# A change to a kernel

A Trainium2 kernel in Tile. Each change is traced through the code before it is run; then its result is given, and at the end why.

## The inputs

From the reference program:

~~~python
kernel_name = 'mk_gnn_resnorm_d1_gnn_r8_3df9fb'
_drawn_inputs = setup_inputs
def setup_inputs(seed: int=0):
    np.random.seed(seed)
    _w = jnp.asarray
    def _rec_inputs():
        import jax
        import jax.numpy as jnp
        _gk = jax.random.key(seed)
        x = -0.0006008 + 1.001 * jax.random.normal(jax.random.fold_in(_gk, 1), (6250, 128), jnp.float32)
        src = jax.random.randint(jax.random.fold_in(_gk, 2), (100000,), 0, 6250, jnp.int32)
        dst = jax.random.randint(jax.random.fold_in(_gk, 3), (100000,), 0, 6250, jnp.int32)
        _o = jnp.argsort(dst, stable=True)
        src = src[_o]
        dst = dst[_o]
        edge_attr_128 = 0.000167468 + 1.0002 * jax.random.normal(jax.random.fold_in(_gk, 11), (100000, 128), jnp.float32)
        return (x, src, dst, edge_attr_128)
    x, src, dst, edge_attr_128 = _rec_inputs()
    def _L0_gnn_setup():
        import jax, jax.numpy as jnp
        import numpy as np
        N_NODES = 2500
        N_EDGES = 40000
        D = 128
        LN_EPS = 1e-05
        key = jax.random.key(seed)
        k1, k2, k3, k4 = jax.random.split(key, 4)
        x = jax.random.normal(k1, (N_NODES, D), dtype=jnp.float32)
        edge_index = jax.random.randint(k2, (2, N_EDGES), 0, N_NODES, dtype=jnp.int64)
        edge_attr = jax.random.normal(k3, (N_EDGES, D), dtype=jnp.float32)
        W = jax.random.normal(k4, (3 * D, D), dtype=jnp.float32) / np.sqrt(3 * D)
        b = jnp.zeros((D,), dtype=jnp.float32)
        gamma = jnp.ones((D,), dtype=jnp.float32)
        beta = jnp.zeros((D,), dtype=jnp.float32)
        return {'x': x, 'edge_index': edge_index, 'edge_attr': edge_attr, 'W': W, 'b': b, 'gamma': gamma, 'beta': beta}
    _L0_gnn_all = _L0_gnn_setup()
    _L0_gnn_in = {k: v for k, v in _L0_gnn_all.items() if k in ('W', 'b', 'gamma', 'beta')}
    del _L0_gnn_all
    return {'x': x, 'src': src, 'dst': dst, 'edge_attr_128': edge_attr_128, 'L0_gnn_W': _L0_gnn_in['W'], 'L0_gnn_b': _L0_gnn_in['b'], 'L0_gnn_gamma': _L0_gnn_in['gamma'], 'L0_gnn_beta': _L0_gnn_in['beta']}
def setup_inputs(seed=0):
    import zlib
    import numpy as np
    out = dict(_drawn_inputs(seed))
    spreads = {'L0_gnn_b': (0.0, 0.1), 'L0_gnn_gamma': (1.0, 0.2), 'L0_gnn_beta': (0.0, 0.1)}
    factors = {}
    for name, (base, spread) in spreads.items():
        noise = np.random.default_rng([zlib.crc32(name.encode()), seed]).standard_normal(out[name].shape)
        drawn = base * np.exp(spread * noise) if base else spread * noise
        out[name] = jnp.asarray(drawn.astype(out[name].dtype))
    for name, factor in factors.items():
        out[name] = (out[name] * factor).astype(out[name].dtype)
    return out
~~~

## The kernel

This version passes the check below. Parts that the changes do not touch are left out, as marked.

~~~python
from contextlib import ExitStack
import concourse.bass as bass
import concourse.tile as tile
from concourse import mybir
from concourse._compat import with_exitstack
from concourse.masks import make_identity
F32 = mybir.dt.float32
BF16 = mybir.dt.bfloat16
F16 = mybir.dt.float16
I32 = mybir.dt.int32
AF = mybir.ActivationFunctionType
ALU = mybir.AluOpType
AX = mybir.AxisListType
P = 128
D = 128
LN_EPS = 1e-5
N = 6250
E = 100000
TILES = 782
LAST = E - (TILES - 1) * P
NB, BN = 50, 125
RUN = 8
PLACE_SLOTS = 7
NPAD = 6400
PT = 4
WN = 42
TABLES = [(0, 512), (0, 1536), (0, NPAD)]
PIECES = 196
DIRECT = 3
# ... lines 30 to 36 stand in the diff
          (80, 2, 128, [40, 40]),
          (78, 2, 128, [39, 29, 10])]
FULL = 68
UNITS = ((0, 3), (6, 9), (12, 15), (18, 21))
HALVES = tuple(p for u in UNITS for p in u)
EARLY = 19
TMAX = 44
BY_PE = 4
FN = 2
LAST_Y = 6
PG = 7
PG_AT = 192
XG = 4
ROW = 132
# ... lines 51 to 53 left out
def first_tiles():
    out = [0]
    for n, _, _, _ in SPLITS:
        out.append(out[-1] + n)
    assert out[-1] == TILES
    return out
def dram_ap(t, offset, ap):
    return bass.AP(tensor=t.tensor, offset=t.offset + offset, ap=ap)
def col_bc(t, n):
    return t.unsqueeze(2).to_broadcast([t.shape[0], t.shape[1], n])
def row_bc(t, n):
    return t.unsqueeze(1).to_broadcast([t.shape[0], n, t.shape[1]])
def flat(t):
    return t.rearrange("p t d -> p (t d)")
FO = 4
READY = {"u": 13.5, "x": 25.5, "pool": 24.5}
RANK = {"O": -1.5, "T": 0.4, "U": -3.2, "S": 0.3, "K": 4.4, "Q": 6.1, "R": -2.7, "V": 4.1, "C":
# ... lines 71 to 77 left out
    def __init__(self, engine, weight, lag, after, rank, takes=(), gives=(), ready=0.0):
        self.engine, self.weight, self.lag, self.after = engine, weight, lag, after
# ... lines 80 to 94 left out
def last_steps(old, units, halves, n):
    steps = {}
    first = len(old) + len(units)
# ... lines 98 to 193 left out
def in_order(steps):
    free = {e: 0.0 for e in ("PE", "DVE", "ACT", "SP")}
# ... lines 196 to 202 left out
    def at(r):
# ... lines 204 to 230 left out
    while todo:
# ... lines 232 to 242 left out
        pick = None
        for found in best.values():
            t0 = min(found)[0]
            rank, t, key = min((r, t, k) for t, r, k in found if t <= t0 + LOOK)
            if pick is None or t < pick[0]:
                pick = (t, key)
# ... lines 249 to 252 left out
        free[step.engine] = end[key]
        out.append(key)
    return sorted(out, key=lambda k: start[k]), start, bank
def fast_path(ctx, tc, io, bad_d):
    nc = tc.nc
    first_tile = first_tiles()
    const = ctx.enter_context(tc.tile_pool(name="const", bufs=1))
    dram = ctx.enter_context(tc.tile_pool(name="dram", bufs=1, space=bass.MemoryType.DRAM))
    psum = ctx.enter_context(tc.tile_pool(name="psum", bufs=1, space=bass.MemoryType.PSUM))
# ... lines 262 to 268 left out
    sorted_d = [dram.tile([NB * k * P + 2 * (n - k) * P, ROW], F32, name=f"sorted{s}")
                for s, (n, k, _, _) in enumerate(SPLITS)]
    tabs = ctx.enter_context(tc.tile_pool(name="tabs", bufs=1))
    place_pool = ctx.enter_context(tc.tile_pool(name="place", bufs=1))
    edge = ctx.enter_context(tc.tile_pool(name="edge", bufs=2))
    early = ExitStack()
    setup = early.enter_context(tc.tile_pool(name="setup", bufs=1))
    proj_pool = early.enter_context(tc.tile_pool(name="proj", bufs=2))
    xT_of = {}
    def load_x(g, k, queue=nc.sync):
        xT = proj_pool.tile([P, XG * P], F32, name="xT", bufs=3)
        n = min(XG * P, (NPAD, TABLES[1][1])[k] - g * XG * P)
        queue.dma_start(xT[:, :n], io[("xT", "xN")[k]][:, g * XG * P:g * XG * P + n])
        xT_of[g, k] = xT
    n0 = SPLITS[0][3][0]
    b_bc = const.tile([P, D], F32, name="b_bc")
    gamma_row = const.tile([1, D], F32, name="gamma_row")
    gamma_bc = const.tile([P, D], F32, name="gamma_bc")
    beta_bc = const.tile([P, D], F32, name="beta_bc")
    w3 = const.tile([P, 3, D], F32, name="w3")
    w_in = io["W"].rearrange("(k p) d -> p k d", p=P)
# ... lines 290 to 297 stand in the diff
    order = ExitStack()
    order.enter_context(tc.manual_schedule(engines={
        mybir.EngineType.Activation, mybir.EngineType.SP}))
    nc.scalar.dma_start(w3[:, 1, :], w_in[:, 1, :])
    nc.sync.dma_start(gamma_row, dram_ap(io["gamma"], 0, [[0, 1], [1, D]]))
# ... lines 303 to 312 stand in the diff
            nc.scalar.dma_start(t, dram_ap(v, 0, [[0, P], [1, D]]))
    iota_i = const.tile([P, P], I32, name="iota_i")
    nc.gpsimd.iota(iota_i, pattern=[[1, P]], base=0, channel_multiplier=0)
    part_i = const.tile([P, 1], I32, name="part_i")
    nc.gpsimd.iota(part_i, pattern=[[1, 1]], base=0, channel_multiplier=1)
    ident = const.tile([P, P], F32, name="ident")
    make_identity(nc, ident)
    row_i = setup.tile([2, P], I32, name="row_i")
    nc.gpsimd.iota(row_i, pattern=[[0, P]], base=0, channel_multiplier=1)
    second_row = const.tile([2, P], BF16, name="second_row")
    nc.gpsimd.tensor_copy(second_row, row_i)
    minus_h = const.tile([P, P], BF16, name="minus_h")
    nc.gpsimd.tensor_scalar(minus_h, ident, -1.0, None, op0=ALU.mult)
    ones_h = const.tile([P, P], BF16, name="ones_h")
    nc.vector.memset(ones_h, 1.0)
    iota_row = const.tile([P, P], F32, name="iota_row")
    beside_t = psum.tile([P, 512], F32, name="beside")
    beside, counts = beside_t[:, :PG_AT], beside_t[:, PG_AT:]
    beta_p = beside_t[:, 512 - P:]
    iota_p, zero_p, at = beside[:, 0:P], beside[:, P:P + 1], beside[:, P + 8:P + 8 + NB]
    part = const.tile([P, 1], F32, name="part")
    before = const.tile([P, P], BF16, name="before")
    ident_h = const.tile([P, P], BF16, name="ident_h")
    ident_f16 = const.tile([P, P], F16, name="ident_f16")
    part_w = const.tile([P, 1], F32, name="part_w")
    over_w = const.tile([P, 2], F32, name="over_w")
    def constants():
        nc.vector.tensor_copy(iota_p, iota_i)
        nc.vector.tensor_copy(iota_row, iota_i)
# ... lines 342 to 358 stand in the diff
        return queue.dma_start(
            dram_ap(sorted_d[s], 2 * (p0 * k * P + f) * ROW,
                    [[RUN * ROW, parts], [2 * k * P * ROW, n], [1, RUN * ROW]]),
            row_bc(flat(empty[:parts, :, :]), n))
    sgn = const.tile([P, D], F32, name="sgn")
    wsum = const.tile([P, 4], F32, name="wsum")
# ... lines 365 to 369 left out
    def signs():
        nc.vector.tensor_scalar(sgn_row, gamma_row, 0.0, 2.0, op0=ALU.is_ge, op1=ALU.mult)
        nc.vector.tensor_scalar(sgn_h, sgn_row, -1.0, None, op0=ALU.add)
        spread = psum.tile([P, PT, P], F32, name="hp", bufs=2)
        nc.tensor.matmul(spread[:, 0, :], ones_h[0:1, :], sgn_h, start=True, stop=True)
        nc.scalar.copy(sgn, spread[:, 0, :])
    def weights(j0, j1):
        nc.vector.tensor_reduce(wsum[:, j0:j1], w3[:, j0:j1, :], axis=AX.X, op=ALU.add)
        nc.vector.tensor_scalar(wmean[:, j0:j1], wsum[:, j0:j1], 1.0 / D, None, op0=ALU.mult)
        for j in range(j0, j1):
            nc.vector.scalar_tensor_tensor(w[:, j, :], w3[:, j, :], wmean[:, j:j + 1], sgn,
                                           op0=ALU.subtract, op1=ALU.mult)
    def weights_beside(j):
        nc.scalar.activation(w[:, j, :], w3[:, j, :], AF.Identity, accum_out=wsum[:, j:j + 1])
        nc.scalar.activation(wmean[:, j:j + 1], wsum[:, j:j + 1], AF.Identity, scale=-1.0 / D)
        nc.scalar.activation(w[:, j, :], w3[:, j, :], AF.Identity, bias=wmean[:, j:j + 1])
        nc.gpsimd.tensor_tensor(w[:, j, :], w[:, j, :], sgn, op=ALU.mult)
    def biases():
        nc.vector.tensor_reduce(wsum[:, 3:4], b_bc.unsqueeze(1), axis=AX.X, op=ALU.add)
        nc.vector.tensor_scalar(wmean[:, 3:4], wsum[:, 3:4], 1.0 / D, None, op0=ALU.mult)
        nc.vector.scalar_tensor_tensor(bias, b_bc, wmean[:, 3:4], sgn, op0=ALU.subtract,
                                       op1=ALU.mult)
    bkt = const.tile([P, TILES], F32, name="bkt")
    bkt_h = const.tile([P, TILES], BF16, name="bkt_h")
    sloc = const.tile([P, TILES], F32, name="sloc")
    src_f = setup.tile([P, TILES], F32, name="src_f")
    def source_blocks(t0, t1):
        source_nodes(t0, t1)
        source_pairs(t0, t1)
    def source_nodes(t0, t1):
        c = slice(t0, t1)
        nc.vector.tensor_copy(src_f[:, c], src_i[:, c])
        nc.vector.tensor_scalar(sloc[:, c], src_f[:, c], 0.5, 1.0 / NB, op0=ALU.add, op1=ALU.mult)
        nc.vector.tensor_scalar(sloc[:, c], sloc[:, c], -0.5, MAGIC, op0=ALU.add, op1=ALU.add)
        nc.vector.tensor_scalar(sloc[:, c], sloc[:, c], -MAGIC, None, op0=ALU.add)
        nc.vector.scalar_tensor_tensor(bkt[:, c], sloc[:, c], -float(NB), src_f[:, c],
# ... lines 406 to 414 stand in the diff
            if u0 < u1:
                nc.vector.scalar_tensor_tensor(bkt[:, u0:u1], src_f[:, u0:u1],
                                               2.0 * k * P - 2.0, bkt[:, u0:u1],
                                               op0=ALU.mult, op1=ALU.add)
        if t1 == TILES:
            for p0 in range(LAST, P, 32):
                nc.vector.memset(bkt_h[p0:p0 + 32, TILES - 1:TILES], 99.0)
    bad = const.tile([P, 9], F32, name="bad")
    nc.vector.memset(bad, 0.0)
    ones_f = const.tile([P, 1], F32, name="ones_f")
    nc.vector.memset(ones_f, 1.0)
    dst_f = setup.tile([HALF, 2, PT * P], F32, name="dst_f")
    drel = setup.tile([HALF, 2, PT * P], BF16, name="drel")
# ... lines 428 to 449 stand in the diff
        nc.vector.tensor_reduce(ends[:, :, 0], dst_f, axis=AX.X, op=ALU.min)
        nc.vector.tensor_reduce(ends[:, :, 1], dst_f, axis=AX.X, op=ALU.max)
        for h in range(2):
            nc.vector.tensor_scalar(ends[:, h, :], ends[:, h, :], dst_f[:, h, 0:1], None,
                                    op0=ALU.subtract)
        nc.vector.tensor_scalar(ends[:, :, 0], ends[:, :, 0], 0.0, None, op0=ALU.is_lt)
        nc.vector.tensor_scalar(ends[:, :, 1], ends[:, :, 1], WN - 0.5, None, op0=ALU.is_gt)
        for h in range(2):
            nc.vector.tensor_tensor(bad[:HALF, h:h + 1], ends[:, h, 0:1], ends[:, h, 1:2],
                                    op=ALU.add)
    base_f = setup.tile([1, PIECES], F32, name="base_f")
    base_t = setup.tile([1, PIECES], F32, name="base_t")
    base_c = const.tile([1, PIECES], I32, name="base_c")
    pieces_of = list(zip(TABLE_FROM, TABLE_FROM[1:]))
    def bases(k):
        if 0 in k:
            nc.vector.tensor_copy(base_f[:, DIRECT:], base_i[:, DIRECT:])
        for i in k:
            (q0, q1), (lo, hi) = pieces_of[i], TABLES[i]
            nc.vector.tensor_scalar(base_t[:, q0:q1], base_f[:, q0:q1], float(lo), float(hi - WN),
                                    op0=ALU.max, op1=ALU.min)
            nc.vector.tensor_scalar(base_c[:, q0:q1], base_t[:, q0:q1], -float(lo), None,
                                    op0=ALU.add)
    def check_bases():
        t = base_t[:, DIRECT:]
        nc.vector.tensor_tensor(t, t, base_f[:, DIRECT:], op=ALU.not_equal)
        nc.vector.tensor_reduce(bad[0:1, 3:4], t.unsqueeze(1), axis=AX.X, op=ALU.add)
# ... lines 477 to 480 left out
    def less(ps, part):
        nc.tensor.matmul(ps, minus_h, part, start=False, stop=True, skip_group_check=True)
    first_x = setup.tile([P, 3, D], BF16, name="first_x")
    def project_first():
        ps_t = psum.tile([P, 512], F32, name="pa")
        ps = ps_t[:, :D]
        nc.tensor.matmul(ps, xF, w[:, 1, :], start=True, stop=False, skip_group_check=True)
        yield
        for i in range(3):
            nc.scalar.copy(first_x[:, i, :], ps)
            yield
            if i < 2:
                less(ps, first_x[:, i, :])
                yield
    def project(g, k):
        nonlocal n_banks
        t0 = g * XG
        m = XG if k == 1 else min(XG, NB - t0)
        xT = xT_of[g, k % 2]
        by_pe = g == 0 and k == 1
        name = ("sel", "sel", "tr", "sel")[n_banks % 4]
        n_banks += 1
        ps = psum.tile([P, XG, P], F32, name=name, bufs=BANKS[name])
        for j in range(m):
            nc.tensor.matmul(ps[:, j, :], xT[:, j * P:(j + 1) * P], w[:, min(k, 1), :],
                             start=j == 0 or not by_pe, stop=not by_pe,
                             skip_group_check=by_pe)
        yield
        full = ps[:, :m, :]
        if k == 0:
            o = [xa[:, t0:t0 + m, i * D:(i + 1) * D] for i in range(3)]
            nc.vector.tensor_tensor(full, full, row_bc(bias, m), op=ALU.add)
            yield
        else:
            xb_t = proj_pool.tile([P, 3, XG, D], BF16, name="xb", bufs=4)
            o = [xb_t[:, i, :m, :] for i in range(3)]
        for i in range(2):
            nc.scalar.copy(o[i], full)
            yield
            if by_pe:
                less(flat(full), flat(o[i]))
                yield
                if i == 1:
                    nc.scalar.copy(o[2], full)
            else:
                nc.vector.tensor_tensor(o[2] if i else full, full, o[i], op=ALU.subtract)
            yield
        if k == 1:
            n0 = g * XG * P
            for (lo, hi), t in zip(TABLES[:2], xb_d):
                if lo <= n0 < hi:
                    np = min(P, (hi - n0) // XG)
                    nc.sync.dma_start(
                        dram_ap(t, (n0 - lo) * D, [[XG * D, np], [(hi - lo) * D, 3], [1, XG * D]]),
                        xb_t[:np].rearrange("p i t d -> p i (t d)"))
        if k == 2:
            nc.sync.dma_start(
                dram_ap(xb_d[2], t0 * D, [[NB * D, P], [NPAD * D, 3], [1, m * D]]),
                xb_t[:, :, :m, :].rearrange("p i t d -> p i (t d)"))
        yield
# ... lines 541 to 544 left out
    def places(s, t0, T):
        oh = place_pool.tile([P, NB, TMAX], BF16, name="oh")
        sc = place_pool.tile([P, NB, TMAX], BF16, name="sc")
        far = place_pool.tile([P, NB, TMAX], F16, name="far")
# ... lines 549 to 552 left out
        parts = [(0, NB)] if early else [(0, NB // 2), (NB // 2, NB)]
        for b0, b1 in parts:
            nc.vector.tensor_tensor(oh_v[:, b0:b1, :], row_bc(bkt_h[:, t0:t0 + T], b1 - b0),
                                    col_bc(iota_p[:, b0:b1], T), op=ALU.is_equal)
            yield
        for b0, b1 in parts:
            nc.vector.tensor_tensor_scan(flat(sc_v[:, b0:b1, :]), flat(oh_v[:, b0:b1, :]),
                                         zero_p.to_broadcast([P, (b1 - b0) * T]),
                                         sc_v[:, b0 - 1, T - 1:T] if b0 else 0.0,
# ... lines 562 to 565 left out
        nc.vector.tensor_copy(end[:, 1:], sc_v[:, :, T - 1])
# ... lines 567 to 571 left out
        nc.tensor.matmul(ps[:, NB:2 * NB], ones_h, cnt, start=True, stop=True)
        yield
        nc.vector.tensor_tensor(at, room[s], ps[:, 0:NB], op=ALU.add)
        nc.vector.tensor_tensor(room[s], room[s], ps[:, NB:2 * NB], op=ALU.add)
        nc.vector.tensor_tensor(at, at, end[:, :NB], op=ALU.subtract)
        for b0, b1 in parts:
            nc.vector.tensor_tensor(far_v[:, b0:b1, :], oh_v[:, b0:b1, :],
                                    col_bc(at[:, b0:b1], T), op=ALU.mult)
            yield
        n_cuts = 4 if T > TMAX // 2 else 1
        cuts = [NB * i // n_cuts for i in range(n_cuts + 1)]
        for b0, b1 in zip(cuts, cuts[1:]):
            nc.vector.tensor_tensor(sc_v[:, b0:b1, :], sc_v[:, b0:b1, :], oh_v[:, b0:b1, :],
                                    op=ALU.mult)
        pos_t = place_pool.tile([P, TMAX], F32, name="pos")
# ... lines 587 to 593 stand in the diff
                nc.tensor.matmul(sums[:, :g * T], wt, flat(v[:, b:b + g, :]),
                                 start=(k == 0 and b == 0), stop=(k == 1 and b + pg >= NB),
                                 skip_group_check=True)
        yield
        nc.vector.tensor_reduce(pos, sums[:, :pg * T].rearrange("p (g t) -> p t g", g=pg),
                                axis=AX.X, op=ALU.add)
        nc.vector.scalar_tensor_tensor(place_i[:, t0:t0 + T], pos, 2.0, bkt[:, t0:t0 + T],
                                       op0=ALU.mult, op1=ALU.add)
        if t0 + T == first_tile[-2] + FULL:
            check_full()
        yield
    def check_full():
# ... lines 606 to 608 left out
        nc.vector.tensor_reduce(red, n.unsqueeze(1), axis=AX.X, op=ALU.max)
        nc.vector.tensor_tensor(bad[:, 2:3], bad[:, 2:3], red, op=ALU.add)
    def check_early():
        n = place_pool.tile([P, NB], F32, name="n_edges")
        nc.vector.tensor_scalar(n, room[0], SPLITS[0][2] - 0.5, None, op0=ALU.is_gt)
        nc.vector.tensor_reduce(bad[:, 4:5], n.unsqueeze(1), axis=AX.X, op=ALU.max)
    def check_room(s):
        for s, r in [(s, room[s])]:
            _, k, f, _ = SPLITS[s]
# ... lines 618 to 622 left out
            red = place_pool.tile([P, 1], F32, name="red")
            nc.vector.tensor_reduce(red, lo.unsqueeze(1), axis=AX.X, op=ALU.max)
            nc.vector.tensor_tensor(bad[:, 2:3], bad[:, 2:3], red, op=ALU.add)
    def all_checks():
        nc.tensor.matmul(counts[0:1, 0:9], ones_f, bad, start=True, stop=True)
        bad_n = const.tile([1, 1], F32, name="bad_n")
        nc.vector.tensor_reduce(bad_n, counts[0:1, 0:9].unsqueeze(1), axis=AX.X, op=ALU.add)
# ... lines 630 to 638 stand in the diff
        t0 = q * PT
        g = min(DG, PIECES - q)
        eT = edge.tile([P, DG * PT * P], F32, name="eT", bufs=3)
        db = edge.tile([P, DG * PT * P], BF16, name="db", bufs=3)
# ... lines 643 to 648 stand in the diff
            nc.sync.dma_start(
                db[:, c0:c1], dram_ap(drel_d, t0 * P + c0, [[0, P], [1, c1 - c0]]))
        held[q // DG] = (eT, db)
    base_of = {}
    def edge_base(q):
        k = sum(q >= x for x in TABLE_FROM[1:-1])
        base_of[q] = nc.values_load(base_c[0:1, q:q + 1], engines=[mybir.EngineType.SP],
                                    min_val=0, max_val=TABLES[k][1] - TABLES[k][0] - WN,
                                    skip_runtime_bounds_check_because="kept inside the table")
    def edge_window(q):
        if q >= PIECES:
            return
        k = sum(q >= x for x in TABLE_FROM[1:-1])
        if q not in base_of:
            edge_base(q)
        base = base_of.pop(q)
        win = edge.tile([P, D], BF16, name="win", bufs=6)
        i = nc.sync.dma_start(win[:3 * WN, :], xb_d[k][:, bass.ds(base, WN), :])
# ... lines 667 to 682 stand in the diff
        if q >= PIECES:
            return
        m = min(PT, TILES - q * PT)
        c0 = q % DG * PT * P
        if q < BY_PE and ("db", q) not in held:
# ... lines 688 to 694 stand in the diff
        m = min(PT, TILES - q * PT)
        c0 = q % DG * PT * P
        eT = held[q // DG][0][:, c0:c0 + m * P]
        hp = psum.tile([P, PT, P], F32, name="hp", bufs=2)
        for j in range(m):
            at = slice(j * P, (j + 1) * P)
            pe(nc.tensor.matmul(hp[:, j, :], eT[:, at], w[:, 2, :], start=j == 0, stop=False,
                                skip_group_check=True), 4)
        held["hp", q] = hp
    def edges(s, q):
        m = min(PT, TILES - q * PT)
        if ("hp", q) not in held:
            features(q)
        hp = held["hp", q]
        oh, win = held.pop(("oh", q)), held.pop(("win", q), None)
        for j in range(m):
            at = slice(j * P, (j + 1) * P)
            if q < DIRECT:
                for i in range(3):
                    pe(nc.tensor.matmul(hp[:, j, :], oh[:, at], first_x[:, i, :], start=False,
                                        stop=j == m - 1 and i == 2, skip_group_check=True))
                continue
            pe(nc.tensor.matmul(hp[:, j, :], oh[:3 * WN, at], win[:3 * WN, :],
                                start=False, stop=j == m - 1, skip_group_check=True))
    def evict(s, q):
        t0 = q * PT
        m = min(PT, TILES - t0)
        hs, hp = hs_all[q % HS], held.pop(("hp", q))
        if q > 0:
            nc.scalar.copy(hs[:, :m, 0:D], hp[:, :m, :])
        nc.scalar.copy(hs[:, :m, D], sloc[:, t0:t0 + m])
        if q == 0:
            nc.scalar.copy(hs[:, :m, 0:D], hp[:, :m, :])
        waiting.extend((s, q, j) for j in range(m))
# ... lines 729 to 731 left out
    waiting = []
    def scatters(n, tied):
        total, seen, at = sum(c for _, c in done), 0, []
# ... lines 735 to 739 left out
        for k, (s, q, j) in enumerate(waiting[:n]):
# ... lines 741 to 750 left out
            if tied:
                tc.add_manual_dep(i.ins, at[k].name, written, reason="rows behind products")
# ... lines 753 to 760 left out
        del waiting[:n]
    late = {}
    def open_late():
        early.close()
        late["blk"] = ctx.enter_context(tc.tile_pool(name="blk", bufs=2))
        late["fin"] = ctx.enter_context(tc.tile_pool(name="fin", bufs=2))
# ... lines 767 to 796 left out
    def load_unit(a, b):
        u = [u for u, _ in UNITS].index(a)
        if u % 2 == 0:
            t = place_pool.tile([P, NB, TMAX], BF16, name=("oh", "sc", "far")[u // 2])
# ... lines 801 to 803 left out
        for j, p in ((0, a), (2, b)):
# ... lines 805 to 809 left out
            for name in full_scatters:
                tc.add_manual_dep(i.ins, name, written, reason="rows of the full tiles")
# ... lines 812 to 820 left out
    class Pair:
        def __init__(self, s, p, half=False):
# ... lines 823 to 830 left out
        def rows(self):
# ... lines 832 to 837 left out
                t = edge.tile([P, DG * PT * P], F32, name="eT", bufs=3)
# ... lines 839 to 844 left out
        def turn(self, name="tr"):
            self.ohn = late["blk"].tile([P, KMAX, P], BF16, name="ohn", bufs=RINGS["ohn"])
            half = self.ohe.bitcast(BF16)
# ... lines 848 to 855 left out
        def seed(self, g, copy=nc.scalar.copy, name="sel"):
# ... lines 857 to 865 left out
        def pick(self, g):
# ... lines 867 to 888 left out
        def scale(self, g):
# ... lines 890 to 902 left out
        def betas(self, y):
            new = psum.tile([P, PT, P], F32, name="sel", bufs=BANKS["sel"])
            nc.tensor.matmul(new[:, 0:2, :], ident, y, start=True, stop=False,
                             skip_group_check=True)
# ... lines 907 to 937 left out
    class Finish:
# ... lines 939 to 948 left out
        def result(self):
# ... lines 950 to 954 left out
            at = self.b0 - (NB - LAST_Y)
# ... lines 956 to 960 left out
        def last_sums(self, j, pa, new):
            if j == 0:
                self.total = late["fin"].tile([P, FN], F32, name="total", bufs=8)
                self.part = late["fin"].tile([P, FN, D], F32, name="part", bufs=1)
# ... lines 965 to 989 left out
        def moved(self):
            fin = late["fin"]
            self.shift = fin.tile([P, FN], F32, name="shift", bufs=6)
            nc.vector.scalar_tensor_tensor(self.shift, self.total, -1.0 / D, self.rstd,
                                           op0=ALU.mult, op1=ALU.mult)
        def end_block(self, j, engine):
            y = self.y
            if engine is nc.scalar:
                nc.scalar.activation(y[:, j, :], y[:, j, :], AF.Identity,
                                     bias=self.shift[:, j:j + 1], scale=self.rstd[:, j:j + 1])
            else:
                engine.tensor_scalar(y[:, j, :], y[:, j, :], self.rstd[:, j:j + 1],
                                     self.shift[:, j:j + 1], op0=ALU.mult, op1=ALU.add)
        def store(self, queue):
            queue.dma_start(io["out"][:, self.b0 * D:(self.b0 + self.n) * D], flat(self.y))
    n_split = len(SPLITS)
    def run(g, n=1):
        for _ in range(n):
            next(g, None)
    n_step = 8
    pieces = []
    for s in range(n_split):
        t = first_tile[s]
        for T in SPLITS[s][3]:
            pieces.append((t / PT, places(s, t, T), T, s))
            t += T
        assert t == first_tile[s + 1]
    order = ExitStack()
    order.enter_context(tc.manual_schedule(engines={
        mybir.EngineType.PE, mybir.EngineType.DVE, mybir.EngineType.Activation,
        mybir.EngineType.SP}))
    tr = psum.tile([P, PT, P], F32, name="tr", bufs=BANKS["tr"])
    def turning(n):
        for _ in range(n):
            nc.tensor.matmul(flat(tr), ones_h, row_bc(ones_h, PT), start=True, stop=True)
# ... lines 1025 to 1082 stand in the diff
    loads = {2 * g + n_proj[1] - 2: (g, 0) for g in range(1, n_proj[0])}
    n_todo = len(todo)
    others = {0: late_loads, 5: lambda: load_x(0, 0),
              4: lambda: nc.sync.dma_start(src_i[:, 8 * n0:], io["srcT"][:, 8 * n0:]),
              1: lambda: bases(range(1, len(TABLES))),
              8: lambda: source_blocks(8 * n0, first_tile[1]),
              18: lambda: source_nodes(first_tile[1], TILES // 2),
              20: lambda: source_pairs(first_tile[1], TILES // 2),
              40: lambda: source_nodes(TILES // 2, TILES),
              42: lambda: source_pairs(TILES // 2, TILES),
# ... lines 1093 to 1107 stand in the diff
            free += each
        assert at_slots[-1] < want
        for x in at_slots:
            steps_at.setdefault(x, []).append(g)
        if n + 1 == len(pieces) or pieces[n + 1][3] != s:
            checks.append((at_slots[-1] + 1, lambda s=s: check_room(s)))
    checks.append((at_slots[-1] + 3, all_checks))
# ... lines 1115 to 1123 left out
    def second(step):
        return lambda x: step(x) if len(x.groups) > 1 else None
    def only(step):
        return lambda x: step(x) if len(x.groups) == 1 else None
    FLOW = [(14, lambda x: x.add()), (11, second(lambda x: (x.root(1), x.scale(1)))),
            (9, lambda x: (x.root(0), x.scale(0))), (13, lambda x: x.sums()),
            (8, second(lambda x: x.pick(1))), (6, lambda x: x.pick(0)),
            (7, second(lambda x: x.seed(1))), (5, second(lambda x: x.seed(0))),
            (3, only(lambda x: x.seed(0))),
            (3, only(lambda x: x.turned())),
            (9, second(lambda x: x.square(1))), (7, lambda x: x.square(0)),
            (4, second(lambda x: x.turned())), (2, second(lambda x: x.turn())),
# ... lines 1136 to 1138 left out
    def work(n):
        nonlocal n_steps
        for _ in range(n):
            for off, step in FLOW:
# ... lines 1143 to 1149 left out
                if off == 0:
# ... lines 1151 to 1155 left out
    due = [(first_tile[s] // PT + LAG, (s - 1) * 2 * NB) for s in range(1, n_split)]
    due.append((-(-TILES // PT) + ENDQ, n_old * 4 + ENDS))
    def steps_due(q):
        for (q0, n0), (q1, n1) in zip(due, due[1:]):
            if q0 <= q < q1:
                return n0 + (n1 - n0) * (q - q0) // (q1 - q0)
# ... lines 1162 to 1171 left out
    for s, (n_tiles, _, _, _) in enumerate(SPLITS):
        p0, p1 = first_tile[s] // PT, -(-first_tile[s + 1] // PT)
        slots = p1 - p0
        for i in range(slots):
            q = p0 + i
            for g in groups:
                run(g)
            while ahead <= min(q + 4, 3 + q + q // 3):
                edge_loads(ahead)
                edge_window(ahead)
# ... lines 1182 to 1204 stand in the diff
            if s == 0:
                if todo and (q in (2, 3) or q > 8 and (q % 4 or q > 16)):
                    groups = groups[-5:] + [project(*todo.pop(0))]
                    run(groups[-1])
                    if n_todo - len(todo) in loads:
                        load_x(*loads.pop(n_todo - len(todo)))
                clear_pairs(0, 1 + i % 2 if 1 <= i else 0)
            if q in others:
                others.pop(q)()
        if s == 0:
            assert not todo and not loads
# ... lines 1216 to 1218 left out
    assert all(len(y.groups) == 1 for y in x)
# ... lines 1220 to 1227 left out
    def squares(i):
        ss, j0 = ss_of(i), PT - x[i].k
        sq = late["blk"].tile([P, PT, P], F32, name="sq")
        for j in range(x[i].k):
            nc.scalar.activation(sq[:, j, :], x[i].sel[0][:, j, :], AF.Square, scale=float(D),
                                 accum_out=ss[:, j0 + j:j0 + j + 1])
    def span(i):
        return slice(PT - x[i].k, PT + FN if i >= FO else PT)
    def root(i):
        x[i].std[0] = late["blk"].tile([P, PT + FN], F32, name="std6", bufs=8)
        nc.scalar.activation(x[i].std[0][:, span(i)], ss_of(i)[:, span(i)], AF.Sqrt, bias=eps,
                             scale=1.0 / D ** 3)
# ... lines 1240 to 1281 left out
    def loads_of(tag, i):
# ... lines 1283 to 1286 left out
        else:
            assert not waiting
# ... lines 1289 to 1326 left out
    for key in steps:
        if flag is None and starts[key] >= READY["pool"]:
            assert not waiting
# ... lines 1330 to 1333 left out
        if waiting and key[0] in "KM":
# ... lines 1335 to 1350 left out
G_GROUP = 4
G_NODES = 8
def general_path(ctx, tc, io):
# ... lines 1354 to 1357 left out
    const = ctx.enter_context(tc.tile_pool(name="g_const", bufs=1))
    dram = ctx.enter_context(tc.tile_pool(name="g_dram", bufs=1, space=bass.MemoryType.DRAM))
    psum = ctx.enter_context(tc.tile_pool(name="g_psum", bufs=2, space=bass.MemoryType.PSUM))
# ... lines 1361 to 1363 left out
    groups = [(b0, min(G_NODES, NB - b0)) for b0 in range(0, NB, G_NODES)]
# ... lines 1365 to 1372 left out
        nc.vector.tensor_scalar(g, v.bitcast(I32), 1, None, op0=ALU.logical_shift_right)
# ... lines 1374 to 1382 left out
    ident = const.tile([P, P], F32, name="g_ident")
# ... lines 1384 to 1395 left out
    before = const.tile([P, P], F32, name="g_before")
    nc.vector.tensor_scalar(before, kmm, 0.0, None, op0=ALU.is_ge)
# ... lines 1398 to 1401 left out
    with tc.tile_pool(name="g_node", bufs=2) as node:
# ... lines 1403 to 1424 left out
        parts = P if n else E - e0
# ... lines 1426 to 1429 left out
    with tc.tile_pool(name="g_load", bufs=2) as load, tc.tile_pool(name="g_work", bufs=2) as work:
        for e0, parts, n in chunks:
# ... lines 1432 to 1446 left out
            for j0 in range(0, n, G_GROUP):
# ... lines 1448 to 1465 left out
                first = work.tile([P, G_GROUP], F32, name="g_first")
# ... lines 1467 to 1477 left out
                eT = work.tile([P, G_GROUP, P], F32, name="g_eT")
# ... lines 1479 to 1518 left out
    with tc.tile_pool(name="g_fin", bufs=2) as fin:
# ... lines 1520 to 1540 left out
def kernel(**inputs):
# ... lines 1542 to 1556 left out
    srcT = np.pad(src, (0, pad)).reshape(TILES, P).T
    eT = np.pad(ea, ((0, pad), (0, 0))).T
    dstC = np.pad(dst, (0, PIECES * PT * P - E), mode="edge").reshape(PIECES, PT * P)
# ... lines 1560 to 1568 left out
    io = {k[3:]: nc.dram_tensor(k, v.shape, mybir.dt.from_np(v.dtype), kind="ExternalInput").ap()
          for k, v in arrays.items()}
    io["out"] = nc.dram_tensor("out", (P, NB * D), F32, kind="ExternalOutput").ap()
# ... lines 1572 to 1575 left out
~~~

## The check

Each version is built for the chip and then run in the instruction-level simulator with its race detector on. The run must end, and the outputs must be finite and agree with the reference within bounds. A version can fail by a data race, a semaphore race, a deadlock, NaN or inf, wrong values, a read of memory that it has not written, or a refusal by the build. The simulator fills memory that was never written with NaN and refuses most reads of bytes that still belong to an earlier tile. Tile gives a tile its slot at its first write; tiles of one tag take their slots in the order in which the code first writes them, while other ready work may be reordered; a deadlock over slots is found when the kernel is built.

## Change 1, to the kernel above

~~~diff
--- before.py
+++ after.py
@@ -30,7 +30,7 @@
 TABLE_FROM = [DIRECT, 13, 45, PIECES]
 HALF = PIECES // 2
 BANKS = {"hp": 2, "sel": 3, "tr": 1}
-SPLITS = [(168, 4, 320, [12, 24, 44, 44, 44]),
+SPLITS = [(168, 4, 320, [8, 16, 28, 40, 38, 38]),
           (168, 4, 320, [42, 42, 42, 42]),
           (168, 4, 320, [42, 42, 42, 42]),
           (120, 3, 192, [40, 40, 40]),
@@ -290,8 +290,7 @@
     src_i = setup.tile([P, TILES], I32, name="src_i")
     dst_i = setup.tile([HALF, 2, PT * P], I32, name="dst_i")
     base_i = setup.tile([1, PIECES], I32, name="base_i")
-    first_i = setup.tile([2, 2, PT * P], I32, name="first_i")
-    first_h = setup.tile([2, 2, PT * P], BF16, name="first_h")
+    first_i = setup.tile([P, DIRECT, PT * P], I32, name="first_i")
     xF = setup.tile([P, P], F32, name="xF")
     eps = const.tile([P, 1], F32, name="eps")
     nc.vector.memset(eps, LN_EPS)
@@ -303,10 +302,12 @@
     nc.scalar.dma_start(xF, io["xF"])
     nc.sync.dma_start(src_i[:, :8 * n0], io["srcT"][:, :8 * n0])
     nc.scalar.dma_start(w3[:, 2, :], w_in[:, 2, :])
-    nc.sync.dma_start(first_i, io["dstC"][0:2])
     warm = const.tile([P, 1], F32, name="warm")
     nc.scalar.activation(warm, eps, AF.Sqrt)
     order.close()
+    def load_first(q):
+        nc.sync.dma_start(first_i[:, q, :],
+                          dram_ap(io["dstC"], q * PT * P, [[0, P], [1, PT * P]]))
     def late_loads():
         nc.scalar.dma_start(w3[:, 0, :], w_in[:, 0, :])
         for t, v in ((b_bc, io["b"]), (beta_bc, io["beta"]), (gamma_bc, io["gamma"])):
@@ -342,17 +343,19 @@
         nc.vector.tensor_copy(part, part_i)
         nc.vector.memset(zero_p, 0.0)
         nc.vector.tensor_scalar(before, iota_row, part, None, op0=ALU.is_gt)
-    def pool_constants():
+    def identities():
+        nc.gpsimd.tensor_copy(ident_h, ident)
+        nc.gpsimd.tensor_copy(ident_f16, ident)
+    def window_rows():
         for i in range(2):
             nc.gpsimd.tensor_scalar(over_w[:, i:i + 1], part, (i + 1) * WN - 0.5, float(WN),
                                     op0=ALU.is_gt, op1=ALU.mult)
         nc.gpsimd.tensor_tensor(part_w, part, over_w[:, 0:1], op=ALU.subtract)
         nc.gpsimd.tensor_tensor(part_w, part_w, over_w[:, 1:2], op=ALU.subtract)
-        nc.gpsimd.tensor_copy(ident_h, ident)
-        nc.gpsimd.tensor_copy(ident_f16, ident)
     empty = const.tile([P, RUN, ROW], F32, name="empty")
-    nc.gpsimd.memset(empty, 0.0)
-    nc.gpsimd.memset(empty[:, :, D:D + 1], 200.0)
+    def make_empty():
+        nc.scalar.activation(flat(empty), ones_f.to_broadcast([P, RUN * ROW]), AF.Copy, scale=0.0)
+        nc.scalar.activation(empty[:, :, D], ones_f.to_broadcast([P, RUN]), AF.Copy, scale=200.0)
     def clear(s, p0, n, queue):
         _, k, f, _ = SPLITS[s]
         parts = 2 * (k * P - f) // RUN
@@ -406,9 +409,14 @@
                                        op0=ALU.mult, op1=ALU.add)
         nc.vector.tensor_copy(bkt_h[:, c], bkt[:, c])
     def source_pairs(t0, t1):
+        halved(t0, t1)
+        paired(t0, t1)
+    def halved(t0, t1):
         c = slice(t0, t1)
         nc.vector.tensor_scalar(src_f[:, c], bkt[:, c], 0.5, -0.25, op0=ALU.mult, op1=ALU.add)
         nc.vector.tensor_scalar(src_f[:, c], src_f[:, c], MAGIC, None, op0=ALU.add)
+    def paired(t0, t1):
+        c = slice(t0, t1)
         nc.vector.tensor_scalar(src_f[:, c], src_f[:, c], -MAGIC, None, op0=ALU.add)
         for s, (_, k, _, _) in enumerate(SPLITS):
             u0, u1 = max(t0, first_tile[s]), min(t1, first_tile[s + 1])
@@ -428,22 +436,23 @@
     first_f = setup.tile([HALF, 2], F32, name="first_f")
     def windows(k):
         if k == 0:
-            nc.gpsimd.tensor_copy(first_f, dst_i[:, :, 0])
-            nc.gpsimd.tensor_scalar(first_f, first_f, -1.0, None, op0=ALU.mult)
+            nc.scalar.activation(first_f, dst_i[:, :, 0], AF.Identity, scale=-1.0)
         else:
             nc.scalar.activation(drel[:, k - 1, :], dst_i[:, k - 1, :], AF.Identity,
                                  bias=first_f[:, k - 1:k])
     def keep_windows():
         nc.sync.dma_start(drel_d.rearrange("(p h) e -> p (h e)", h=2), flat(drel))
     def check_first():
-        for h, parts in ((0, 2), (1, 1)):
+        for h, n in ((0, 2), (1, DIRECT - 2)):
+            rows = dst_f[0:1, 0:n, :]
+            nc.vector.tensor_copy(rows, first_i[0:1, 2 * h:2 * h + n, :])
             for i, (pick, off, limit) in enumerate(((ALU.max, ALU.is_gt, P - 0.5),
                                                     (ALU.min, ALU.is_lt, -0.5))):
-                far = setup.tile([2, 1], F32, name="far_first")
-                nc.vector.tensor_reduce(far[:parts], first_h[:parts, h:h + 1, :], axis=AX.X,
-                                        op=pick)
+                far = setup.tile([1, 1], F32, name="far_first")
+                nc.vector.tensor_reduce(far, rows.rearrange("p h e -> p (h e)").unsqueeze(1),
+                                        axis=AX.X, op=pick)
                 c = 5 + 2 * h + i
-                nc.vector.tensor_scalar(bad[:parts, c:c + 1], far[:parts], limit, None, op0=off)
+                nc.vector.tensor_scalar(bad[0:1, c:c + 1], far, limit, None, op0=off)
     def check_windows():
         nc.vector.tensor_copy(flat(dst_f), flat(dst_i))
         ends = setup.tile([HALF, 2, 2], F32, name="ends")
@@ -587,7 +596,7 @@
         pos = pos_t[:, :T]
         yield
         sums = counts
-        pg = PG if T > 12 else 13
+        pg = PG if T > 12 else 17
         for k, (wt, v) in enumerate(((ident_f16, far_v), (ident_h, sc_v))):
             for b in range(0, NB, pg):
                 g = min(pg, NB - b)
@@ -630,9 +639,38 @@
         nc.vector.tensor_copy(bad_d, bad_n)
     HS, DG = 8, 2
     hs_all = [const.tile([P, PT, ROW], F32, name=f"hs{i}") for i in range(HS)]
-    for h in hs_all:
-        nc.gpsimd.memset(h[:, :, D:ROW], 0.0)
     held = {}
+    def pads(i0, i1):
+        for h in hs_all[i0:i1]:
+            nc.gpsimd.memset(h[:, :, D:ROW], 0.0)
+    def hot_first(q, c0, c1):
+        if q not in hot_of:
+            hot_of[q] = edge.tile([P, PT * P], BF16, name="ohd", bufs=3)
+        nc.gpsimd.tensor_scalar(hot_of[q][:, c0:c1], first_i[:, q, c0:c1], part, None,
+                                op0=ALU.is_equal)
+        held["oh", q] = hot_of[q]
+    hot_of = {}
+    def features_half(q, h, j):
+        t = 2 * h + j
+        eT = held[q // DG][0][:, (q % DG * PT + t) * P:(q % DG * PT + t + 1) * P]
+        if j == 0:
+            held["half", q, h] = psum.tile([P, PT, P], F32, name="hp", bufs=2)
+        nc.tensor.matmul(held["half", q, h][:, j, :], eT, w[:, 2, :], start=j == 0, stop=False,
+                         skip_group_check=True)
+    def edges_half(q, h):
+        for j in range(2):
+            at = slice((2 * h + j) * P, (2 * h + j + 1) * P)
+            for i in range(3):
+                nc.tensor.matmul(held["half", q, h][:, j, :], held["oh", q][:, at],
+                                 first_x[:, i, :], start=False, stop=j == 1 and i == 2,
+                                 skip_group_check=True)
+    def evict_half(q, h):
+        if h == 0:
+            nc.scalar.copy(hs_all[q][:, :, D], sloc[:, q * PT:(q + 1) * PT])
+        nc.scalar.copy(hs_all[q][:, 2 * h:2 * h + 2, 0:D], held.pop(("half", q, h))[:, 0:2, :])
+        if h == 1:
+            held.pop(("oh", q))
+            waiting.extend((0, q, j) for j in range(PT))
     def edge_loads(q):
         if q % DG or q >= PIECES:
             return
@@ -643,6 +681,8 @@
         for n in ([(0, g)] if q else [(i, 1) for i in range(g)]):
             c0, c1 = n[0] * PT * P, min((n[0] + n[1]) * PT * P, (TILES - t0) * P)
             nc.sync.dma_start(eT[:, c0:c1], io["eT"][:, t0 * P + c0:t0 * P + c1])
+            if q == 0 and n[0] == 0:
+                load_x(0, 1)
             c1 = (n[0] + n[1]) * PT * P
             if q + n[0] < BY_PE:
                 continue
@@ -667,16 +707,16 @@
         held["win", q] = win
         return i
     def edge_spread(q):
-        row = q // 2
+        assert q // 2 == 1
         db = psum.tile([P, PT * P], F32, name="sel", bufs=BANKS["sel"])
-        nc.tensor.matmul(db, (ones_h[0:1, :], second_row)[row],
-                         (first_h if q < DIRECT else drel)[0:row + 1, q % 2, :],
+        nc.tensor.matmul(db, second_row,
+                         drel[0:2, q % 2, :],
                          start=True, stop=True)
         held["spread", q] = db
     def edge_near(q):
         if ("spread", q) not in held:
             edge_spread(q)
-        near = setup.tile([P, PT * P], BF16, name="near", bufs=2)
+        near = setup.tile([P, PT * P], BF16, name="near", bufs=1)
         nc.scalar.copy(near, held.pop(("spread", q)))
         held["db", q] = near
     def edge_hot(q):
@@ -688,7 +728,7 @@
             edge_near(q)
         db = held.pop(("db", q)) if q < BY_PE else held[q // DG][1][:, c0:c0 + m * P]
         oh = edge.tile([P, PT * P], BF16, name="ohd", bufs=3)
-        nc.vector.tensor_scalar(oh[:, :m * P], db, part if q < DIRECT else part_w, None,
+        nc.vector.tensor_scalar(oh[:, :m * P], db, part_w, None,
                                 op0=ALU.is_equal)
         held["oh", q] = oh
     def features(q):
@@ -1025,58 +1065,75 @@
     opening = ExitStack()
     opening.enter_context(tc.manual_schedule(engines={mybir.EngineType.Pool}))
     turning(6)
-    constants()
-    signs()
-    turning(3)
-    nc.gpsimd.tensor_copy(flat(first_h), flat(first_i))
-    weights_beside(1)
-    source_nodes(0, n0)
-    for q in range(DIRECT):
-        edge_spread(q)
-    near_x = project_first()
-    run(near_x)
-    groups = [project(0, 1)]
-    first, second = pieces[0][1], pieces[1][1]
+    load_first(0)
     edge_loads(0)
+    for q in range(1, DIRECT):
+        load_first(q)
     nc.sync.dma_start(dst_i, io["dstC"])
-    load_x(0, 1)
     nc.scalar.dma_start(base_i, io["base"])
     load_x(1, 1)
     load_x(2, 1)
-    pool_constants()
+    constants()
+    signs()
+    turning(5)
+    hot_first(0, 0, 2 * P)
+    hot_first(0, 2 * P, 4 * P)
+    weights_beside(1)
+    source_nodes(0, n0)
+    near_x = project_first()
+    run(near_x)
+    identities()
     weights_beside(2)
-    windows(0)
+    first, second = pieces[0][1], pieces[1][1]
     run(near_x)
-    edge_near(0)
     run(first, 3)
     run(near_x)
-    edge_hot(0)
     run(first)
-    run(near_x, 3)
-    features(0)
-    edges(0, 0)
+    halved(0, n0)
+    hot_first(1, 0, PT * P)
+    hot_first(2, 0, PT * P)
+    pads(0, HS)
+    window_rows()
+    features_half(0, 0, 0)
+    run(near_x, 2)
+    features_half(0, 0, 1)
+    run(near_x)
+    edges_half(0, 0)
+    evict_half(0, 0)
     run(first, 2)
-    edge_near(1)
+    paired(0, n0)
+    run(first)
+    features_half(0, 1, 0)
+    features_half(0, 1, 1)
+    edges_half(0, 1)
+    evict_half(0, 1)
+    run(first)
+    groups = [project(0, 1)]
+    run(groups[0])
+    features_half(1, 0, 0)
+    features_half(1, 0, 1)
+    edges_half(1, 0)
+    windows(0)
     windows(1)
+    run(groups[0])
+    evict_half(1, 0)
+    source_blocks(n0, 8 * n0)
+    run(second, 2)
+    features_half(1, 1, 0)
+    run(groups[0], 2)
+    features_half(1, 1, 1)
+    edges_half(1, 1)
     windows(2)
+    run(groups[0])
+    evict_half(1, 1)
     keep_windows()
-    source_pairs(0, n0)
-    run(first)
-    evict(0, 0)
-    edge_hot(1)
-    run(first)
     run(groups[0], 2)
-    features(1)
-    edge_near(2)
+    bases([0])
+    run(second, 3)
     run(groups[0])
-    edges(0, 1)
-    run(groups[0])
-    evict(0, 1)
-    run(groups[0], 3)
+    make_empty()
     edge_loads(2)
-    source_blocks(n0, 8 * n0)
-    bases([0])
-    edge_hot(2)
+    opening.close()
     opening.close()
     todo = [(g, 1) for g in range(1, n_proj[1])]
     todo += [(g, k) for g in range(n_proj[0]) for k in (2, 0)]
@@ -1093,15 +1150,15 @@
               2: lambda: weights(0, 1), 3: biases, 10: check_early, 35: check_first, 36: check_windows,
               37: check_bases, 38: cuts, 44: lambda: open_late()}
     steps_at = {}
-    free = 9
+    free = 6
     checks = []
     for n, (want, g, T, s) in enumerate(pieces):
         if n == 0:
             continue
         if n == 1:
-            at_slots = [0, 0, 0, 2, 2, 2, 2, 2]
+            at_slots = [0, 0, 0]
         elif n == 2:
-            at_slots = [2, 3, 4, 5, 5, 6, 6, 7, 7, 8, 8]
+            at_slots = [2, 2, 3, 3, 3, 4, 4, 5, 5, 5, 5]
         else:
             each = T / 42 * PLACE_SLOTS
             at_slots = [int(free + i * each / 10) for i in (0, 1, 2, 3, 4, 4, 5, 6, 7, 8, 9)]
@@ -1182,23 +1239,18 @@
                 ahead += 1
             if s + 1 < n_split and i >= slots - (30 if s else 26):
                 clear_pairs(s + 1, 1 if slots > NB // 2 else 2)
-            if q not in (0, 2):
+            if q not in (0,):
                 edge_hot(q + 2)
-            if q not in (0, 1, 3):
+            if q not in (0, 1):
                 edges(s, q)
             n = steps_due(q + 1) - n_steps
             work(min(n, 1))
-            if q not in (0, 1, 3):
+            if q not in (0, 1):
                 evict(s, q)
             if not TIE[0] <= q < TIE[1]:
                 scatters(len(waiting), False)
             for g in steps_at.pop(q, []):
                 run(g)
-                if q == 2 and ("oh", 3) in held:
-                    edges(s, 3)
-                    evict(s, 3)
-            if q == 2:
-                edge_hot(4)
             work(n - 1)
             if TIE[0] < q < TIE[1]:
                 scatters(len(waiting) - PT, True)
~~~

### Trace

1. Hunks in order.
- `SPLITS[0]` pieces: `[12, 24, 44, 44, 44]` become `[8, 16, 28, 40, 38, 38]`. The name `n0` reads the first of these.
- `first_i` becomes `[P, DIRECT, 512]` I32 and `first_h` goes. `load_first(q)` broadcasts one dst row to 128 partitions.
- `pool_constants` is split into `identities` and `window_rows`. `empty` is now filled by ScalarE in `make_empty`.
- `source_pairs` is split into `halved` and `paired`, over `src_f` and `bkt`.
- `windows(0)` moves to ScalarE. `check_first` reads `first_i` through `dst_f`.
- `pg` for short pieces goes from 13 to 17.
- New: `pads`, `hot_first`, `features_half`, `edges_half`, `evict_half` (tags `ohd`, `hp`; `hs_all`).
- `edge_loads(0)` issues `load_x(0, 1)`. `near` goes to one buffer. `edge_spread` and `edge_hot` lose the direct case.
- The opening is rewritten, with `opening.close()` written twice.
- `free` goes from 9 to 6, with new `at_slots` for pieces 1 and 2. The loop conditions around q = 0 to 4 change.

2. Pieces: 8+16+28+40+38+38 = 168, so `assert t == first_tile[s + 1]` holds. Piece tile ranges are 0-8, 8-24, 24-52, 52-92, 92-130, 130-168. Every T is at most TMAX = 44. This closes on the assert, but the ranges matter in step 10.

3. `first_i` space: the old pair took 2·512·4 + 2·512·2 = 6144 bytes per partition, and the new tile takes 3·512·4 = 6144. `near` frees 1024. Setup does not grow from these. `load_first` writes `first_i[:, q, :]` for q = 0, 1, 2 before `hot_first` reads it under the same name, so those bytes have a writer.

4. `hot_first` is a GpSimd `tensor_scalar` from SBUF int32 to SBUF bf16 with `part` as pointer scalar. No PSUM operand appears, so the Trainium skill's bar on GpSimd touching PSUM (PSUM page) is respected. `part` is written in `constants()`, called before the first `hot_first`.

5. `empty`: does any store read it before `make_empty`? `clear_pairs(0, 1 + i % 2 if 1 <= i else 0)` asks for none at i = 0, and the loop comes after the opening. `ones_f` is memset where it is defined, above. The copies give 1·0 = 0 and 1·200 = 200. The body of `clear_pairs` is left out; nothing printed reads `empty` earlier.

6. The half tiles: each half takes its own `hp` bank. `start=j == 0` clears that bank, and j = 1 finds clear bits and overwrites its own columns. `edges_half` then accumulates three `first_x` parts with `start=False`. `near_x` advances by 1+1+1+2+1 = 6 resumptions, which reaches the third `scalar.copy` (matmul, copy, less, copy, less, copy), before the first `edges_half(0, 0)`. `first_x[:, 2, :]` is therefore written. Each half is evicted before a third live `hp` is first written: (0,0) before (0,1), (0,1) before (1,0). That closes on the `evict_half` calls.

7. `ohd` with three buffers: q = 0, 1, 2 come from `hot_first`, and q = 3 from `edge_hot(3)` at loop q = 1. Slot reuse waits only on readers of q = 0, all issued in the opening. At loop q = 0 `edge_hot` is skipped, while `edges(0, 2)` at q = 2 pops `("oh", 2)`, made by `hot_first`. `edge_spread` with `assert q // 2 == 1` sees only q = 3, since BY_PE is 4. No gap there.

8. `counts` width is 512-192 = 320 columns. 17·8 = 136, 7·28 = 196 and 7·40 = 280 all fit. With pg = 17 the groups are 17, 17, 16, and the first, widest one starts the bank. `check_first` copies rows 0-1, then row 2, into `dst_f[0:1, 0:n, :]`. Its columns 5 to 8 of `bad` stay inside 9. `check_windows` rewrites `dst_f` later, at 36.

9. `opening.close()` twice: an ExitStack that is already emptied runs nothing on the second call. `load_x(0, 1)` is traced in `edge_loads(0)` before `project(0, 1)` looks up `xT_of[0, 1]`. Both close.

10. Who writes `bkt_h` before each piece reads it? With `n0 = SPLITS[0][3][0]` = 8, the writers in trace order are:
- `source_nodes(0, n0)`: columns 0-8.
- `source_blocks(n0, 8 * n0)`: columns 8-64, in the opening.
- `8: lambda: source_blocks(8 * n0, first_tile[1])`: columns 64-168, in slot 8.
The `src_i` tail load, `src_i[:, 8 * n0:]`, is in slot 4.

Readers: `row_bc(bkt_h[:, t0:t0 + T], ...)`, in the first products of `places`. Piece 0 reads 0-8, and piece 1 reads 8-24 after `source_blocks(n0, 8 * n0)`. Piece 2 starts in slot 2 and reads 24-52, below 64. All three are covered.

11. Piece 3 (n = 3) has T = 40 and t0 = 52, so it reads columns 52-92. Its slots: `each = T / 42 * PLACE_SLOTS` = 40/42·7 = 6.67, and `free = 6`. `int(free + i * each / 10)` gives 6 for i = 0, 6 for i = 1 (6.67), 7 for i = 2 (7.33) and 8 for i = 3.

Could left-out lines in `places` delay the read past slot 8? Lines 549 to 552 must at least set `oh_v`, `sc_v`, `far_v` and `early`, which are used right after, so there is no room for several yields. Even one leading yield would leave a resumption in slot 6 that issues the `is_equal`.

Within a slot, `for g in steps_at.pop(q, [])` also precedes `others.pop(q)()`. The read in slot 6 is thus traced two slots before the only write of columns 64-91.

12. Does anything else write those columns earlier? `bkt_h` comes from `const.tile` with no memset over it except `bkt_h[p0:p0 + 32, TILES - 1:TILES]`, for the last column. The printed `others` entries at 18 and 40 start from tile 168. No earlier writer is printed. DVE is under `manual_schedule` here, so its code order stands, and Tile has no earlier write to make the read wait for.

For contrast, before the change 8·12 = 96 columns were ready, piece 2 ended at 80, and piece 3 (80-124) began in slot 9, after slot 8. Moving `free` to 6 while `8 * n0` shrank to 64 removed that margin.

13. Later pieces: piece 4 (92-130) starts at 6 + 6.67 = 12.67, so in slot 12, after slot 8. Only piece 3 is affected.

14. Ranking: the one certain fault is the read of `bkt_h[:, 64:92]` in slot 6 on VectorE, before `source_blocks(64, 168)` in slot 8. It does not depend on timing. The bytes were never written, so the read itself should be reported. NaN or wrong places are what would follow if it were let through. Steps 3 to 9 add no earlier fault. The forecast is a failure by an unwritten read.

Verdict before the run: it reads memory that it has not written, or goes out of bounds (chance of passing: 4 in 100).

### Result

The version read memory that it had not written, or went out of bounds.

~~~text
RuntimeError: Attempt to read data for sbuf tensor bkt_h_148 (id: 42) accessed memory that's partially uninitialized
~~~

## Trying a fix

Steps 10 to 12 already found this fault. `bkt_h_148` is the tile `bkt_h`, "partially uninitialized" in columns 64 to 91 of piece 3's 52 to 91. A repair has to write them before slot 6 but after slot 4 loads `src_i[:, 8 * n0:]`; slot 5 is the place.

~~~diff
--- before.py
+++ after.py
@@ -1140,8 +1140,7 @@
     loads = {2 * g + n_proj[1] - 2: (g, 0) for g in range(1, n_proj[0])}
     n_todo = len(todo)
-    others = {0: late_loads, 5: lambda: load_x(0, 0),
+    others = {0: late_loads, 5: lambda: (load_x(0, 0), source_blocks(8 * n0, first_tile[1])),
               4: lambda: nc.sync.dma_start(src_i[:, 8 * n0:], io["srcT"][:, 8 * n0:]),
               1: lambda: bases(range(1, len(TABLES))),
-              8: lambda: source_blocks(8 * n0, first_tile[1]),
               18: lambda: source_nodes(first_tile[1], TILES // 2),
               20: lambda: source_pairs(first_tile[1], TILES // 2),
~~~

Slot 5 follows the tail load of `src_i` in slot 4 and precedes piece 3's first comparison in slot 6, so columns 64 to 167 of `bkt_h` have a writer in VectorE's code order. The order of the `xT` loads stays and no tile grows. VectorE may wait for the load, without a cycle. The remaining risk is a later fault that this read hid, in the left-out lines or in the new opening. Chance of passing: 88 in 100.

The patched version passed the check.

The run confirms that no read of unwritten `bkt_h` is left; it was not run on a chip. The patch cures the fault and gives up the slots between the tail load and its first reader on VectorE. "A repair has to write them before slot 6 but after slot 4" is too strong: a larger first `src_i` load would let the opening's `source_blocks` write them. The message itself names no columns.

## Why change 1 failed

The rule that memory never written may as a rule not be read is the check's; the order comes from the code. The earlier kernel was protected by 96 ready columns and by `free = 9`, which put its piece of tiles 80-123 in slot 9, after the slot 8 write. A chip would be harmed too: by code order the comparison reads leftover SBUF before its only write. The resulting values are not run.

The trace in hindsight. The forecast was right, by the true cause: steps 10 to 12 decide it. One slip, in step 12: "entries at 18 and 40 start from tile 168". Only the entry at 18 does; the one at 40 starts at `TILES // 2`, 391. Neither reaches 64-91.

Step 11 guessed about left-out lines 549 to 552, and step 5 left the body of `clear_pairs` open. The guess is harmless: a first read pushed to slot 8 would still precede the write, as `run(g)` comes before `others.pop(q)()`. Step 14's "NaN or wrong places" is not run. The failing run settles the doubt over another, unprinted writer of `bkt_h`, and the patched version, which moves only the write, passed.

To carry over. When a change resizes the first piece or moves pieces to earlier slots, recompute every range derived from that size, such as `8 * n0`, and check for each piece that its columns are written before its first read in code order: in the opening, in an earlier slot, or earlier in the same slot.
